# Retiming of the row-maximum pipeline in the attention phases: spread table, self-attention lead and flip placement

A Trainium2 kernel in raw Bass, reviewed for correctness before it was run.

## The reference

~~~python
import numpy as np
import jax
import jax.numpy as jnp
def _softmax(x, axis=-1):
    return jax.nn.softmax(x, axis=axis)
def _gelu(x):
    return jax.nn.gelu(x, approximate=True)
def _silu(x):
    return jax.nn.silu(x)
def _sigmoid(x):
    return jax.nn.sigmoid(x)
def _layernorm(x, axis=-1, eps=1e-05):
    m = jnp.mean(x, axis=axis, keepdims=True)
    v = jnp.var(x, axis=axis, keepdims=True)
    return (x - m) / jnp.sqrt(v + eps)
def _scatter_add(tgt, idx, src, axis=0):
    return tgt.at[idx].add(src)
def _segment_sum(src, seg, n):
    return jax.ops.segment_sum(src, seg, n)
kernel_name = 'mk_xattn_seq_d2_seqx_r4_44d6f7'
def setup_inputs(seed: int=0):
    np.random.seed(seed)
    _w = jnp.asarray
    def _rec_inputs():
        import jax
        import jax.numpy as jnp
        _rk = jax.random.key(seed)
        x = -0.0001548 + 1 * jax.random.normal(jax.random.fold_in(_rk, 1), (2, 512, 320), jnp.float32)
        _lenS = 512 - jax.random.randint(jax.random.fold_in(_rk, 7), (2,), 0, max(1, 512 // 4) + 1, jnp.int32)
        _lenS2 = 1024 - jax.random.randint(jax.random.fold_in(_rk, 8), (2,), 0, max(1, 1024 // 4) + 1, jnp.int32)
        _ctx_768P = jax.random.normal(jax.random.fold_in(_rk, 11), (2, 16, 192), jnp.float32)
        _ctx_768c = jax.random.dirichlet(jax.random.fold_in(_rk, 511), 0.3 * jnp.ones((16,), jnp.float32), (2, 1024))
        _ctx_768t = jnp.einsum('bsk,bkd->bsd', _ctx_768c, _ctx_768P)
        _ctx_768t = _ctx_768t * jax.lax.rsqrt(jnp.mean(jnp.square(_ctx_768t)) + 1e-12) * 0.953939
        ctx_768 = 0.00141353 + 0.998943 * (_ctx_768t + 0.3 * jax.random.normal(jax.random.fold_in(_rk, 611), (2, 1024, 192), jnp.float32))
        return (x, ctx_768)
    x, ctx_768 = _rec_inputs()
    def _L0_xattn_setup():
        import jax, jax.numpy as jnp
        import numpy as np
        HEADS = 8
        NUM_TOKENS = 4
        CROSS_ATTENTION_DIM = 192
        def _mha(q, k, v, heads=HEADS):
            B, Sq, H = q.shape
            Sk = k.shape[1]
            d = H // heads
            qh = q.reshape(B, Sq, heads, d).transpose(0, 2, 1, 3)
            kh = k.reshape(B, Sk, heads, d).transpose(0, 2, 1, 3)
            vh = v.reshape(B, Sk, heads, d).transpose(0, 2, 1, 3)
            scores = jnp.einsum('bhqd,bhkd->bhqk', qh, kh) * jnp.asarray(d, q.dtype) ** (-0.5)
            probs = jax.nn.softmax(scores, axis=-1)
            out = jnp.einsum('bhqk,bhkd->bhqd', probs, vh)
            return out.transpose(0, 2, 1, 3).reshape(B, Sq, H)
        key = jax.random.key(seed)
        ks = jax.random.split(key, 10)
        B, S, H, CAD, T = (4, 256, 320, CROSS_ATTENTION_DIM, NUM_TOKENS)
        sc = 0.02
        return {'hidden_states': jax.random.normal(ks[0], (B, S, H), jnp.float32), 'encoder_hidden_states': jax.random.normal(ks[1], (B, 77 + T, CAD), jnp.float32), 'Wq': jax.random.normal(ks[2], (H, H), jnp.float32) * sc, 'Wk': jax.random.normal(ks[3], (CAD, H), jnp.float32) * sc, 'Wv': jax.random.normal(ks[4], (CAD, H), jnp.float32) * sc, 'Wq_ca': jax.random.normal(ks[5], (T, H), jnp.float32) * sc, 'Wk_ca': jax.random.normal(ks[6], (CAD, H), jnp.float32) * sc, 'Wv_ca': jax.random.normal(ks[7], (CAD, H), jnp.float32) * sc, 'Wout': jax.random.normal(ks[8], (H, H), jnp.float32) * sc, 'b_out': jnp.zeros((H,), jnp.float32)}
    _L0_xattn_all = _L0_xattn_setup()
    _L0_xattn_in = {k: v for k, v in _L0_xattn_all.items() if k in ('Wq', 'Wk', 'Wv', 'Wq_ca', 'Wk_ca', 'Wv_ca', 'Wout', 'b_out')}
    del _L0_xattn_all
    def _L1_xattn_setup():
        import jax, jax.numpy as jnp
        import numpy as np
        D = 320
        H = 20
        DH = D // H
        CTX = 192
        FF_IN = 4 * D
        EPS = 1e-05
        def _ln(x, g, b):
            m = jnp.mean(x, axis=-1, keepdims=True)
            v = jnp.mean(jnp.square(x - m), axis=-1, keepdims=True)
            return (x - m) * jax.lax.rsqrt(v + EPS) * g + b
        def _attn(x, ctx, wq, wk, wv, wo, bo, heads):
            b, n, _ = x.shape
            j = ctx.shape[1]
            dh = wq.shape[1] // heads
            scale = dh ** (-0.5)
            q = (x @ wq).reshape(b, n, heads, dh).transpose(0, 2, 1, 3)
            k = (ctx @ wk).reshape(b, j, heads, dh).transpose(0, 2, 1, 3)
            v = (ctx @ wv).reshape(b, j, heads, dh).transpose(0, 2, 1, 3)
            sim = jnp.einsum('bhid,bhjd->bhij', q, k) * scale
            a = jax.nn.softmax(sim, axis=-1)
            out = jnp.einsum('bhij,bhjd->bhid', a, v)
            out = out.transpose(0, 2, 1, 3).reshape(b, n, heads * dh)
            return out @ wo + bo
        key = jax.random.key(seed)
        ks = jax.random.split(key, 24)
        r = lambda k, shp, s: jax.random.normal(k, shp, dtype=jnp.float32) * s
        d = {'x': r(ks[0], (8, 256, D), 1.0), 'context': r(ks[1], (8, 77, CTX), 1.0), 'heads': H, 'n1_g': jnp.ones((D,), jnp.float32), 'n1_b': jnp.zeros((D,), jnp.float32), 'q1': r(ks[2], (D, D), D ** (-0.5)), 'k1': r(ks[3], (D, D), D ** (-0.5)), 'v1': r(ks[4], (D, D), D ** (-0.5)), 'o1_w': r(ks[5], (D, D), D ** (-0.5)), 'o1_b': jnp.zeros((D,), jnp.float32), 'n2_g': jnp.ones((D,), jnp.float32), 'n2_b': jnp.zeros((D,), jnp.float32), 'q2': r(ks[6], (D, D), D ** (-0.5)), 'k2': r(ks[7], (CTX, D), CTX ** (-0.5)), 'v2': r(ks[8], (CTX, D), CTX ** (-0.5)), 'o2_w': r(ks[9], (D, D), D ** (-0.5)), 'o2_b': jnp.zeros((D,), jnp.float32), 'n3_g': jnp.ones((D,), jnp.float32), 'n3_b': jnp.zeros((D,), jnp.float32), 'ff_w1': r(ks[10], (D, 2 * FF_IN), D ** (-0.5)), 'ff_b1': jnp.zeros((2 * FF_IN,), jnp.float32), 'ff_w2': r(ks[11], (FF_IN, D), FF_IN ** (-0.5)), 'ff_b2': jnp.zeros((D,), jnp.float32)}
        return d
    _L1_xattn_all = _L1_xattn_setup()
    _L1_xattn_in = {k: v for k, v in _L1_xattn_all.items() if k in ('n1_g', 'n1_b', 'q1', 'k1', 'v1', 'o1_w', 'o1_b', 'n2_g', 'n2_b', 'q2', 'k2', 'v2', 'o2_w', 'o2_b', 'n3_g', 'n3_b', 'ff_w1', 'ff_b1', 'ff_w2', 'ff_b2')}
    del _L1_xattn_all
    return {'x': x, 'ctx_768': ctx_768, 'L0_xattn_Wq': _L0_xattn_in['Wq'], 'L0_xattn_Wk': _L0_xattn_in['Wk'], 'L0_xattn_Wv': _L0_xattn_in['Wv'], 'L0_xattn_Wq_ca': _L0_xattn_in['Wq_ca'], 'L0_xattn_Wk_ca': _L0_xattn_in['Wk_ca'], 'L0_xattn_Wv_ca': _L0_xattn_in['Wv_ca'], 'L0_xattn_Wout': _L0_xattn_in['Wout'], 'L0_xattn_b_out': _L0_xattn_in['b_out'], 'L1_xattn_n1_g': _L1_xattn_in['n1_g'], 'L1_xattn_n1_b': _L1_xattn_in['n1_b'], 'L1_xattn_q1': _L1_xattn_in['q1'], 'L1_xattn_k1': _L1_xattn_in['k1'], 'L1_xattn_v1': _L1_xattn_in['v1'], 'L1_xattn_o1_w': _L1_xattn_in['o1_w'], 'L1_xattn_o1_b': _L1_xattn_in['o1_b'], 'L1_xattn_n2_g': _L1_xattn_in['n2_g'], 'L1_xattn_n2_b': _L1_xattn_in['n2_b'], 'L1_xattn_q2': _L1_xattn_in['q2'], 'L1_xattn_k2': _L1_xattn_in['k2'], 'L1_xattn_v2': _L1_xattn_in['v2'], 'L1_xattn_o2_w': _L1_xattn_in['o2_w'], 'L1_xattn_o2_b': _L1_xattn_in['o2_b'], 'L1_xattn_n3_g': _L1_xattn_in['n3_g'], 'L1_xattn_n3_b': _L1_xattn_in['n3_b'], 'L1_xattn_ff_w1': _L1_xattn_in['ff_w1'], 'L1_xattn_ff_b1': _L1_xattn_in['ff_b1'], 'L1_xattn_ff_w2': _L1_xattn_in['ff_w2'], 'L1_xattn_ff_b2': _L1_xattn_in['ff_b2']}
def reference(x, ctx_768, L0_xattn_Wq, L0_xattn_Wk, L0_xattn_Wv, L0_xattn_Wq_ca, L0_xattn_Wk_ca, L0_xattn_Wv_ca, L0_xattn_Wout, L0_xattn_b_out, L1_xattn_n1_g, L1_xattn_n1_b, L1_xattn_q1, L1_xattn_k1, L1_xattn_v1, L1_xattn_o1_w, L1_xattn_o1_b, L1_xattn_n2_g, L1_xattn_n2_b, L1_xattn_q2, L1_xattn_k2, L1_xattn_v2, L1_xattn_o2_w, L1_xattn_o2_b, L1_xattn_n3_g, L1_xattn_n3_b, L1_xattn_ff_w1, L1_xattn_ff_b1, L1_xattn_ff_w2, L1_xattn_ff_b2):
    import jax
    import jax.numpy as jnp
    def _L0_xattn_ref(hidden_states, encoder_hidden_states, Wq, Wk, Wv, Wq_ca, Wk_ca, Wv_ca, Wout, b_out):
        import jax, jax.numpy as jnp
        import numpy as np
        HEADS = 8
        NUM_TOKENS = 4
        CROSS_ATTENTION_DIM = 192
        def _mha(q, k, v, heads=HEADS):
            B, Sq, H = q.shape
            Sk = k.shape[1]
            d = H // heads
            qh = q.reshape(B, Sq, heads, d).transpose(0, 2, 1, 3)
            kh = k.reshape(B, Sk, heads, d).transpose(0, 2, 1, 3)
            vh = v.reshape(B, Sk, heads, d).transpose(0, 2, 1, 3)
            scores = jnp.einsum('bhqd,bhkd->bhqk', qh, kh) * jnp.asarray(d, q.dtype) ** (-0.5)
            probs = jax.nn.softmax(scores, axis=-1)
            out = jnp.einsum('bhqk,bhkd->bhqd', probs, vh)
            return out.transpose(0, 2, 1, 3).reshape(B, Sq, H)
        residual = hidden_states
        unet_size = residual.shape[1]
        end_pos = encoder_hidden_states.shape[1] - NUM_TOKENS
        enc = encoder_hidden_states[:, :end_pos, :]
        ca = encoder_hidden_states[:, end_pos:, :]
        query = hidden_states @ Wq
        keyt = enc @ Wk
        valt = enc @ Wv
        hs = _mha(query, keyt, valt)
        ca_q1 = jnp.einsum('btc,th->bch', ca, Wq_ca)
        indices = np.linspace(0, CROSS_ATTENTION_DIM - 1, unet_size).astype(np.int64)
        ca_q1 = ca_q1[:, indices, :]
        ca_hs1 = _mha(ca_q1, residual, residual)
        ca_q2 = ca_hs1 @ Wq
        ca_k2 = ca @ Wk_ca
        ca_v2 = ca @ Wv_ca
        ca_hs2 = _mha(ca_q2, ca_k2, ca_v2)
        out = hs + ca_hs2
        out = out @ Wout + b_out
        out = out + residual
        return out
    def _L1_xattn_ref(x, context, heads, n1_g, n1_b, q1, k1, v1, o1_w, o1_b, n2_g, n2_b, q2, k2, v2, o2_w, o2_b, n3_g, n3_b, ff_w1, ff_b1, ff_w2, ff_b2):
        import jax, jax.numpy as jnp
        import numpy as np
        D = 320
        H = 20
        DH = D // H
        CTX = 192
        FF_IN = 4 * D
        EPS = 1e-05
        def _ln(x, g, b):
            m = jnp.mean(x, axis=-1, keepdims=True)
            v = jnp.mean(jnp.square(x - m), axis=-1, keepdims=True)
            return (x - m) * jax.lax.rsqrt(v + EPS) * g + b
        def _attn(x, ctx, wq, wk, wv, wo, bo, heads):
            b, n, _ = x.shape
            j = ctx.shape[1]
            dh = wq.shape[1] // heads
            scale = dh ** (-0.5)
            q = (x @ wq).reshape(b, n, heads, dh).transpose(0, 2, 1, 3)
            k = (ctx @ wk).reshape(b, j, heads, dh).transpose(0, 2, 1, 3)
            v = (ctx @ wv).reshape(b, j, heads, dh).transpose(0, 2, 1, 3)
            sim = jnp.einsum('bhid,bhjd->bhij', q, k) * scale
            a = jax.nn.softmax(sim, axis=-1)
            out = jnp.einsum('bhij,bhjd->bhid', a, v)
            out = out.transpose(0, 2, 1, 3).reshape(b, n, heads * dh)
            return out @ wo + bo
        h1 = _ln(x, n1_g, n1_b)
        x = _attn(h1, h1, q1, k1, v1, o1_w, o1_b, heads) + x
        h2 = _ln(x, n2_g, n2_b)
        x = _attn(h2, context, q2, k2, v2, o2_w, o2_b, heads) + x
        h3 = _ln(x, n3_g, n3_b)
        proj = h3 @ ff_w1 + ff_b1
        a, g = jnp.split(proj, 2, axis=-1)
        ff = a * jax.nn.gelu(g, approximate=False) @ ff_w2 + ff_b2
        return ff + x
    x = _L0_xattn_ref(x, ctx_768, L0_xattn_Wq, L0_xattn_Wk, L0_xattn_Wv, L0_xattn_Wq_ca, L0_xattn_Wk_ca, L0_xattn_Wv_ca, L0_xattn_Wout, L0_xattn_b_out)
    x = _L1_xattn_ref(x, ctx_768, 20, L1_xattn_n1_g, L1_xattn_n1_b, L1_xattn_q1, L1_xattn_k1, L1_xattn_v1, L1_xattn_o1_w, L1_xattn_o1_b, L1_xattn_n2_g, L1_xattn_n2_b, L1_xattn_q2, L1_xattn_k2, L1_xattn_v2, L1_xattn_o2_w, L1_xattn_o2_b, L1_xattn_n3_g, L1_xattn_n3_b, L1_xattn_ff_w1, L1_xattn_ff_b1, L1_xattn_ff_w2, L1_xattn_ff_b2)
    return x
_drawn_inputs = setup_inputs
def setup_inputs(seed=0):
    import zlib
    import numpy as np
    out = dict(_drawn_inputs(seed))
    spreads = {'L0_xattn_b_out': (0.0, 0.1),
     'L1_xattn_n1_g': (1.0, 0.2),
     'L1_xattn_n1_b': (0.0, 0.1),
     'L1_xattn_o1_b': (0.0, 0.1),
     'L1_xattn_n2_g': (1.0, 0.2),
     'L1_xattn_n2_b': (0.0, 0.387),
     'L1_xattn_o2_b': (0.0, 0.1),
     'L1_xattn_n3_g': (1.0, 0.2),
     'L1_xattn_n3_b': (0.0, 0.1),
     'L1_xattn_ff_b1': (0.0, 0.1),
     'L1_xattn_ff_b2': (0.0, 0.1)}
    factors = {'L0_xattn_Wq': 8.0, 'L0_xattn_Wk': 8.0, 'L0_xattn_Wq_ca': 43.706, 'L0_xattn_Wk_ca': 26.742}
    for name, (base, spread) in spreads.items():
        noise = np.random.default_rng([zlib.crc32(name.encode()), seed]).standard_normal(out[name].shape)
        drawn = base * np.exp(spread * noise) if base else spread * noise
        out[name] = jnp.asarray(drawn.astype(out[name].dtype))
    for name, factor in factors.items():
        out[name] = (out[name] * factor).astype(out[name].dtype)
    return out
~~~

## The kernel before

This version passed the check below.

Parts that the change does not touch are left out, as marked.

~~~python
import numpy as np
import concourse.bass as bass
from concourse import mybir
F32 = mybir.dt.float32
F32R = mybir.dt.float32r
ALU = mybir.AluOpType
ACT = mybir.ActivationFunctionType
AX = mybir.AxisListType
B, SQ, D = 2, 512, 320
SK, DC = 1024, 192
TOK = B * SQ
TT = TOK // 128
FTILES = [(0, 128), (128, 128), (256, 64)]
KF = len(FTILES)
CT, CP = 2, 96
NCA = 4
UQ = DC
H0, D0 = 8, 40
H1, D1 = 20, 16
FF = 4 * D
FT = FF // 128
EPS = 1e-5
RING = 4
PRING = 4
SBANKS = (4, 5, 6)
SPREAD = {1: ((0, 3), (3, 4)), 2: ((0, 1), (1, 2), (2, 4))}
OBANK = 7
class Attention:
    def __init__(self, name, heads, d, width, terms_q, terms_k, nq, qt, keys, lead):
        self.name, self.heads, self.d = name, heads, d
        self.width = width
        self.g = 128 // width
        self.pairs = self.g // 2
        self.groups = B * heads // self.g
        self.terms_q, self.terms_k = terms_q, terms_k
        self.rows = max(96, d * len(terms_q))
        self.nq, self.qt, self.nqt = nq, qt, nq // qt
        self.keys = keys
        self.kt = -(-keys // 128)
        self.size = [min(128, keys - 128 * t) for t in range(self.kt)]
        self.chunks = [(c, min(512, keys - c)) for c in range(0, keys, 512)]
        self.items = [(j, q, c) for j in range(self.g) for q in range(self.nqt) for c in range(len(self.chunks))]
        self.per_step = len(self.items) // self.kt
        self.lead = lead
        self.cols = self.g * self.nqt
        self.scale = float(d) ** -0.5
        self.shift = 2
        self.loops = (self.groups - 2) // 3
        assert self.kt < lead < 2 * self.kt + 1 and len(self.items) % self.kt == 0
HH_L = (0, 0, 1)
H_LH = (0, 1, 0)
HHLL = (0, 0, 1, 1)
HLHL = (0, 1, 0, 1)
A_MAIN = Attention("main", H0, D0, 64, HH_L, H_LH, SQ, 128, SK - NCA, 13)
A_CA = Attention("ca", H0, D0, 64, HH_L, H_LH, UQ, 96, SQ, 6)
A_SELF = Attention("self", H1, D1, 32, HHLL, HLHL, SQ, 128, SQ, 7)
A_CROSS = Attention("cross", H1, D1, 32, HHLL, HLHL, SQ, 128, SK, 12)
class At:
    def __init__(self, loop, off):
        self.loop, self.off = loop, off
        self.slot = off % 3
    def plus(self, k):
        return At(self.loop, self.off + k)
    def times(self, per, k=0):
        return self.loop * (3 * per) + (self.off * per + k)
    def turn(self, per, k=0):
        return self.loop * per + ((self.off // 3 + 1) * per + k)
def build(nc, ins, out_dram):
    at = [16512]
    def place(name, shape, dt=F32, offset=None):
        size = int(np.prod(shape[1:])) * 4
        if offset is None:
            offset = at[0]
            at[0] += -(-size // 32) * 32
        return nc.alloc_sbuf_tensor_at(name, shape, dt, offset=offset)
    def region(size):
        start = at[0]
        at[0] += size
        return start
    ident = place("ident", [128, 128])
    params = place("params", [128, 38])
    brows = place("brows", [128, 4, D])
    onehot = place("onehot", [CP, 2, SQ])
    hmask = place("hmask", [128, KF, H0 * NCA])
    w_s0 = place("w_s0", [128, KF, D])
    w_s1 = place("w_s1", [128, KF, D])
    w_s2 = place("w_s2", [128, KF, D])
    w_pad_a = place("w_pad_a", [128, 5, D])
    w_pad_b = place("w_pad_b", [128, 5, D])
    act_t = place("act_t", [128, KF, TOK])
    resid = place("resid", [128, TT, D])
    r1 = region(max(16384 + 4 * 2560 + 2 * 2560, 20480 + 6144))
    ctx_t = place("ctx_t", [CP, CT, B * SK], offset=r1)
    w_k0 = place("w_k0", [CP, CT, D], offset=r1 + 16384)
    w_v0 = place("w_v0", [CP, CT, D], offset=r1 + 18944)
    w_k2 = place("w_k2", [CP, CT, D], offset=r1 + 21504)
    w_v2 = place("w_v2", [CP, CT, D], offset=r1 + 24064)
    w_kca = place("w_kca", [CP, CT, D], offset=r1 + 26624)
    w_vca = place("w_vca", [CP, CT, D], offset=r1 + 29184)
    out_t = place("out_t", [128, 10, SQ], offset=r1)
    ca_t = place("ca_t", [128, 8, UQ], offset=r1 + 20480)
    r2 = region(3 * 8192 + 3 * 16384 + 3 * 4096 + PRING * 4096)
    q_st = [place(f"q_st{s}", [128, 2048], F32R, offset=r2 + 8192 * s) for s in range(3)]
    k_st = [place(f"k_st{s}", [128, 4096], F32R, offset=r2 + 24576 + 16384 * s) for s in range(3)]
    v_st = [place(f"v_st{s}", [128, 8, 128], F32, offset=r2 + 73728 + 4096 * s) for s in range(3)]
    probs = place("probs", [128, PRING, 2, SQ], F32, offset=r2 + 86016)
    w_ff1 = place("w_ff1", [128, KF, 2 * FF], F32, offset=r2)
    w_ff2 = place("w_ff2", [128, FT, D], F32, offset=r2 + 30720)
    ff_t = place("ff_t", [128, FT, TOK], F32, offset=r2 + 43520)
    gelu = place("gelu", [128, 2, SQ], F32, offset=r2 + 84480)
    split = place("split", [128, RING, 2, SQ], F32R, offset=r2 + 86016)
    r4 = region(4096)
    vpad0 = place("vpad0", [128, 2, H0, 64], offset=r4)
    ep3 = place("ep3", [32, B, SQ], offset=r4)
    vpad1 = place("vpad1", [128, 2, H1, 32])
    maxp = place("maxp", [128, 3, 32])
    negm = place("negm", [128, 3, 16])
    msplit = place("msplit", [16, 3, 2, 128], F32R)
    r5 = region(2048)
    turned = place("turned", [128, SQ], offset=r5)
    back = place("back", [128, SQ])
    recip = place("recip", [128, 32])
    ca_nat = place("ca_nat", [NCA, B, DC], offset=r5)
    r6 = region(2560)
    xhat = place("xhat", [128, 2, D], offset=r6)
    wqca = place("wqca", [NCA, D], offset=r6)
    q2t = place("q2t", [128, KF, UQ], offset=r6)
    stats = place("stats", [128, 6])
    mv = place("mv", [128, TT, 2])
    rstd = place("rstd", [128, TT])
    std = place("std", [128, TT])
    eps = place("eps", [128, 1])
    kbd = place("kbd", [128, B, KF, H0, NCA])
    vbd = place("vbd", [128, B, KF, H0, NCA])
    vw = place("vw", [32, B, D], offset=r1 + 26624)
    p3 = place("p3", [CP, B, 2, 32], offset=r1 + 29184)
    s3 = place("s3", [CP, 2, 32], offset=r1 + 29696)
    assert at[0] <= 229344, at[0]
    PS = nc.alloc_psum_tensor("PS", [128, 8, 512], F32)
    def dram(name, shape):
        return nc.dram_tensor(name, shape, F32, kind="Internal").ap()
    q0_d, x0_d = dram("q0_d", [2, B * D, SQ]), dram("x0_d", [2, B * D, SQ])
    k0_d, cq_d = dram("k0_d", [2, B * D, SK]), dram("cq_d", [2, B * D, UQ])
    q1_d, k1_d = dram("q1_d", [2, B * D, SQ]), dram("k1_d", [2, B * D, SQ])
    q2_d, k2_d = dram("q2_d", [2, B * D, SQ]), dram("k2_d", [2, B * D, SK])
    v0_d, vx_d = dram("v0_d", [8, 128, 8, 128]), dram("vx_d", [8, 128, 4, 128])
    v1_d, v2_d = dram("v1_d", [10, 128, 4, 128]), dram("v2_d", [10, 128, 8, 128])
    count = [0]
    def sem(name):
        count[0] += 1
        return nc.alloc_semaphore(name)
    loads = {
        "a": [(act_t, "x_t"), (w_s0, "Wq")],
        "c": [(ctx_t, "ctx_t"), (w_k0, "Wk"), (wqca, "Wq_ca"), (ca_nat, "ca"), (w_v0, "Wv"), (resid, "x")],
        "b": [(w_k2, "k2"), (w_v2, "v2"), (w_kca, "Wk_ca"), (w_vca, "Wv_ca"), (w_s1, "Wout"),
              (hmask, "hmask"), (ident, "ident"), (onehot, "onehot"),
              (params, "params"), (w_pad_a, "Wout_g"), (w_pad_b, "Wq_g"), (w_s2, "v1")],
    }
    loaded_a, loaded_c, loaded_b = sem("loaded_a"), sem("loaded_c"), sem("loaded_b")
    ALL_A, ALL_C, ALL_B = 16 * len(loads["a"]), 16 * len(loads["c"]), 16 * (len(loads["b"]) + 1)
    def rows_of(dst, b, m, c, n):
        f0, fn = FTILES[m]
        return dst[:, b * D + f0:b * D + f0 + fn, c:c + n].rearrange("t f n -> f t n")
    def feat_job(w, parts, ktiles, src, m, b, c, n, dst):
        f0, fn = FTILES[m]
        return dict(kind="s", mm=[(w[0:p, k, f0:f0 + fn], src(k, p)) for k, p in zip(range(ktiles), parts)],
                    m=fn, n=n, src=None, dst=rows_of(dst, b, m, c, n))
    XP = [128, 128, 64]
    CPS = [CP, CP]
    def x_cols(b):
        return lambda k, p: act_t[0:p, k, b * SQ:(b + 1) * SQ]
    def c_cols(b, c):
        return lambda k, p: ctx_t[0:p, k, b * SK + c:b * SK + c + 512]
    def v_job(mm, layer, dst, b, t):
        return dict(kind="v", mm=mm, layer=layer, src=None,
                    dst=dst[b * (4 if layer == 0 else 5):(b + 1) * (4 if layer == 0 else 5), :, t, :]
                    .rearrange("g p c -> p g c"))
    C_FROM = 2 * B * KF
    B_FROM = C_FROM + B * (2 * KF + KF + 8 + 4)
    def first_jobs():
        jobs = []
        for b in range(B):
            jobs += [feat_job(w_s0, XP, KF, x_cols(b), m, b, 0, SQ, q0_d) for m in range(KF)]
            jobs += [dict(kind="s", mm=None, m=FTILES[m][1], n=SQ, src=x_cols(b)(m, FTILES[m][1]),
                          dst=rows_of(x0_d, b, m, 0, SQ)) for m in range(KF)]
        for b in range(B):
            for c in (0, 512):
                jobs += [feat_job(w_k0, CPS, CT, c_cols(b, c), m, b, c, 512, k0_d) for m in range(KF)]
            jobs += [dict(kind="s", mm=[(wqca[:, FTILES[m][0]:FTILES[m][0] + FTILES[m][1]], ca_nat[:, b, :])],
                          m=FTILES[m][1], n=UQ, src=None, dst=rows_of(cq_d, b, m, 0, UQ)) for m in range(KF)]
            for t in range(8):
                jobs.append(v_job([(ctx_t[0:CP, k, b * SK + t * 128:b * SK + t * 128 + 128], w_v0[0:CP, k, :])
                                   for k in range(CT)], 0, v0_d, b, t))
            for t in range(4):
                j = v_job(None, 0, vx_d, b, t)
                j["src"] = resid[:, b * 4 + t, :]
                jobs.append(j)
        for b in range(B):
            for c in (0, 512):
                jobs += [feat_job(w_k2, CPS, CT, c_cols(b, c), m, b, c, 512, k2_d) for m in range(KF)]
            for t in range(8):
                jobs.append(v_job([(ctx_t[0:CP, k, b * SK + t * 128:b * SK + t * 128 + 128], w_v2[0:CP, k, :])
                                   for k in range(CT)], 1, v2_d, b, t))
        return jobs
    def self_jobs():
        jobs = []
# ... lines 207 to 216 left out
    class Projection:
        def __init__(self, name, jobs):
            self.jobs, ns, nv, nm = [], 0, 0, 0
            for at_, j in enumerate(jobs):
                j["at"] = at_
                if j["kind"] == "s":
                    j["i"], ns = ns, ns + 1
                    if j["mm"]:
                        nm += 1
                        j["mm_count"] = nm
                else:
                    j["i"], nv = nv, nv + 1
                    if j["mm"]:
# ... lines 230 to 239 left out
        def wait_stored(self, eng):
            for s in range(RING):
                n = len(range(s, self.ns, RING))
                if n:
                    eng.wait_ge(self.stored[s], 16 * n)
            for s in range(2):
                n = len(range(s, self.nv, 2))
                if n:
                    eng.wait_ge(self.vstored[s], 16 * n)
# ... lines 249 to 255 left out
    def inputs_in(eng, ph, j):
        if ph is first:
            if j["at"] == C_FROM:
                eng.wait_ge(loaded_c, ALL_C)
            if j["at"] == B_FROM:
                eng.wait_ge(loaded_b, ALL_B)
    def pe_projection(pe, ph):
        for j in ph.jobs:
            inputs_in(pe, ph, j)
            if not j["mm"]:
                continue
            if j["kind"] == "s":
                if j["i"] >= RING:
                    pe.wait_ge(ph.low, j["i"] - RING + 1)
                o = split_bank(j)
            else:
                if j["i"] >= 2:
                    pe.wait_ge(ph.padded, j["i"] - 2 + 1)
                o = value_bank(j)
            for k, (w, a) in enumerate(j["mm"]):
                mm = nc.tensor.matmul(o, w, a, start=(k == 0), stop=(k == len(j["mm"]) - 1))
            mm.then_inc(ph.product, 1)
    def act_projection(act, ph):
        for j in ph.jobs:
# ... lines 280 to 283 left out
            if j["kind"] == "s":
                if i >= RING:
                    act.wait_ge(ph.stored[i % RING], 16 * (i // RING))
                nc.scalar.copy(split[0:j["m"], i % RING, 0, 0:j["n"]],
                               split_bank(j) if j["mm"] else j["src"]).then_inc(ph.high, 1)
            else:
                if i >= 2:
                    act.wait_ge(ph.vstored[i % 2], 16 * (i // 2))
                s = value_bank(j) if j["mm"] else j["src"]
                if j["layer"] == 0:
                    v = s.rearrange("p (h d) -> p h d", d=D0)
                    nc.scalar.copy(vpad0[:, i % 2, :, 0:31], v[:, :, 0:31])
                    nc.scalar.copy(vpad0[:, i % 2, :, 32:41], v[:, :, 31:40]).then_inc(ph.padded, 1)
                else:
                    nc.scalar.copy(vpad1[:, i % 2, :, 0:D1],
                                   s.rearrange("p (h d) -> p h d", d=D1)).then_inc(ph.padded, 1)
    def dve_projection(dve, ph):
        for j in ph.jobs:
            if j["kind"] == "s":
                i = j["i"]
                dve.wait_ge(ph.high, i + 1)
                nc.vector.tensor_tensor(split[0:j["m"], i % RING, 1, 0:j["n"]],
                                        split_bank(j) if j["mm"] else j["src"],
                                        split[0:j["m"], i % RING, 0, 0:j["n"]].bitcast(F32),
                                        ALU.subtract).then_inc(ph.low, 1)
    def sp_projection(sp, ph):
        for j in ph.jobs:
            i = j["i"]
            if j["kind"] == "s":
                sp.wait_ge(ph.low, i + 1)
                sp.dma_start(j["dst"], split[0:j["m"], i % RING, :, 0:j["n"]].bitcast(F32)).then_inc(
                    ph.stored[i % RING], 16)
            else:
                sp.wait_ge(ph.padded, i + 1)
                pad = vpad0 if j["layer"] == 0 else vpad1
                sp.dma_start(j["dst"], pad[:, i % 2, :, :].rearrange("p h w -> p (h w)").rearrange(
                    "p (g c) -> p g c", c=128)).then_inc(ph.vstored[i % 2], 16)
    for a, (qd, kd, vd, dest) in ((A_MAIN, (q0_d, k0_d, v0_d, out_t)), (A_CA, (cq_d, x0_d, vx_d, ca_t)),
                                  (A_SELF, (q1_d, k1_d, v1_d, out_t)), (A_CROSS, (q2_d, k2_d, v2_d, out_t))):
        a.qd, a.kd, a.vd, a.dest = qd, kd, vd, dest
        n = a.name
        a.qk_loaded = [sem(f"{n}_qk_loaded{s}") for s in range(3)]
        a.v_loaded = [sem(f"{n}_v_loaded{s}") for s in range(3)]
        a.m_loaded = [sem(f"{n}_m_loaded{s}") for s in range(3)]
        a.score = sem(f"{n}_score")
        a.score_free = sem(f"{n}_score_free")
        a.neg_ready = sem(f"{n}_neg_ready")
        a.m_high = sem(f"{n}_m_high")
        a.pair = sem(f"{n}_pair")
        a.exp = sem(f"{n}_exp")
        a.used = sem(f"{n}_used")
        a.out_read = sem(f"{n}_out_read")
        a.norm = sem(f"{n}_norm")
        a.out_back = sem(f"{n}_out_back")
        a.out_done = sem(f"{n}_out_done")
    A_MAIN.ones, A_SELF.ones = sem("main_ones"), sem("self_ones")
    def q_view(a, s):
        return q_st[s][:, 0:a.g * a.nq].rearrange("p (j n) -> p j n", j=a.g)
    def k_view(a, s):
        kw = SK if a.keys > SQ else SQ
        return k_st[s][:, 0:a.g * kw].rearrange("p (j n) -> p j n", j=a.g)
    def item_index(a, g, i):
        if isinstance(g.loop, int) and g.loop * 3 + g.off == 0:
            return i, i % 3
        k = i - 1 + (1 if i >= a.per_step else 0)
        per = len(a.items) + 1
        return g.times(per, k), (g.off * per + k) % 3
    def flip_index(a, g):
        per = len(a.items) + 1
        last = isinstance(g.loop, int) and g.loop * 3 + g.off == a.groups - 1
        k = per - 1 + (0 if last else a.per_step)
        return g.times(per, k), (g.off * per + k) % 3
    def max_step(a, g, t):
        n = g.loop * 3 + g.off if isinstance(g.loop, int) else None
        ended = g.plus(-1) if t == 0 and n != 0 and (n is None or n <= a.groups) else None
        if n is not None and n >= a.groups:
            return (ended if n == a.groups else None), []
        return ended, [(i, a.items[i]) for i in range(t * a.per_step, (t + 1) * a.per_step)]
    def ahead(a, g, t):
        return g.plus((t + a.lead) // a.kt), (t + a.lead) % a.kt
    def run_groups(eng, a, body):
        with eng.Fori(0, a.loops) as r:
            for u in range(3):
                body(At(r, u))
        for n in range(3 * a.loops, a.groups):
            body(At(n // 3, n % 3))
    def sp_attention(sp, a, before, previous):
        before.wait_stored(sp)
        if a is A_MAIN:
            sp.wait_ge(a.ones, 1)
        if a is A_SELF:
            sp.wait_ge(a.ones, 2)
        kw = SK if a.keys > SQ else SQ
        rows = a.g * a.d
        def load_qk(g):
            r0 = g.times(rows)
            s = g.slot
            for t, part in enumerate(a.terms_q):
                sp.dma_start(q_view(a, s)[t * a.d:(t + 1) * a.d, :, :].bitcast(F32),
                             a.qd[part, bass.ds(r0, rows), 0:a.nq].rearrange("(j d) n -> d j n", j=a.g)).then_inc(
                    a.qk_loaded[s], 16)
            for t, part in enumerate(a.terms_k):
                sp.dma_start(k_view(a, s)[t * a.d:(t + 1) * a.d, :, :].bitcast(F32),
                             a.kd[part, bass.ds(r0, rows), 0:kw].rearrange("(j d) n -> d j n", j=a.g)).then_inc(
                    a.qk_loaded[s], 16)
        def load_v(g):
            n = g.times(1)
            sp.dma_start(v_st[g.slot][:, 0:a.kt, :],
                         a.vd[bass.ds(n, 1), :, 0:a.kt, :].rearrange("o p t c -> (o p) t c")).then_inc(
                a.v_loaded[g.slot], 16)
        def load_m(g):
            sp.wait_ge(a.score_free, 3 + flip_index(a, g)[0] + 1)
            for part in range(2):
                sp.dma_start(q_st[g.slot][a.rows + part:a.rows + part + 1, 0:a.g * a.nq].bitcast(F32).rearrange(
                    "o (c n) -> o c n", n=a.qt), msplit[0:a.cols, g.slot, part, 0:a.qt].bitcast(F32)).then_inc(
                    a.m_loaded[g.slot], 16)
        for n in range(3):
            if previous is not None:
                last = max(x for x in range(previous.groups) if x % 3 == n) + 1
                steps = previous.kt * previous.pairs
                sp.wait_ge(previous.pair, last * steps)
            load_qk(At(n // 3, n % 3))
            if previous is not None:
                sp.wait_ge(previous.used, PRING + last * steps)
            load_v(At(n // 3, n % 3))
        load_m(At(0, 0))
        def body(g):
            load_m(g.plus(1))
            sp.wait_ge(a.pair, g.times(a.kt * a.pairs, a.kt * a.pairs))
            load_qk(g.plus(3))
            sp.wait_ge(a.used, g.times(a.kt * a.pairs, PRING + a.kt * a.pairs))
            load_v(g.plus(3))
        loops = (a.groups - 3) // 3
        with sp.Fori(0, loops) as r:
            for u in range(3):
                body(At(r, u))
        for n in range(3 * loops, a.groups - 1):
            if n + 3 < a.groups:
                body(At(n // 3, n % 3))
            else:
                load_m(At((n + 1) // 3, (n + 1) % 3))
    def pe_attention(pe, a):
        steps = a.kt * a.pairs
        pe.sem_inc(a.used, PRING)
        def item(g, i, j, q, c):
            k, bank = item_index(a, g, i)
            if i == 0:
                pe.wait_ge(a.qk_loaded[g.slot], g.turn(16 * 2 * len(a.terms_q)))
            pe.wait_ge(a.score_free, k + 1)
            c0, cn = a.chunks[c]
            nc.tensor.matmul(PS[0:a.qt, SBANKS[bank], 0:cn],
                             q_view(a, g.slot)[0:a.rows, j, q * a.qt:(q + 1) * a.qt],
                             k_view(a, g.slot)[0:a.rows, j, c0:c0 + cn],
                             start=True, stop=True).then_inc(a.score, 1)
        def flip(ended):
            k, bank = flip_index(a, ended)
            pe.wait_ge(a.neg_ready, ended.times(1, 1))
            pe.wait_ge(a.score_free, k + 1)
            nc.tensor.transpose(PS[0:a.cols, SBANKS[bank], 0:a.qt],
                                negm[0:a.qt, ended.slot, 0:a.cols],
                                ident[0:a.qt, 0:a.qt]).then_inc(a.score, 1)
        def maxima(g, t, lo=0, hi=4):
            ended, items = max_step(a, g, t)
            n = len(items)
            for i, jqc in items[-(-lo * n // 4):-(-hi * n // 4)]:
                item(g, i, *jqc)
            if ended is not None and hi == 4:
                flip(ended)
        def scores(g, t, p):
            sz = a.size[t]
            if t == 0 and p == 0:
                pe.wait_ge(a.m_loaded[g.slot], g.turn(32))
            q = g.times(steps, t * a.pairs + p)
            bank = 2 * ((g.off * steps + t * a.pairs + p) % 2)
            pe.wait_ge(a.exp, q + 1)
            for half in range(2):
                j = 2 * p + half
                mm = nc.tensor.matmul(PS[0:sz, bank + half, 0:a.nq],
                                      k_view(a, g.slot)[0:a.rows + 2, j, t * 128:t * 128 + sz],
                                      q_view(a, g.slot)[0:a.rows + 2, j, :], start=True, stop=True)
            mm.then_inc(a.pair, 1)
        def values(g, t, p):
            sz, w = a.size[t], a.width
            if t == 0 and p == 0:
                pe.wait_ge(a.v_loaded[g.slot], g.turn(16))
                pe.wait_ge(a.out_read, g.times(1, 1))
            q = g.times(steps, t * a.pairs + p)
            slot = (g.off * steps + t * a.pairs + p) % PRING
            pe.wait_ge(a.exp, q + 3)
            for half in range(2):
                j = 2 * p + half
                mm = nc.tensor.matmul(PS[w * j:w * j + w, OBANK, 0:a.nq],
                                      v_st[g.slot][0:sz, t, w * j:w * j + w],
                                      probs[0:sz, slot, half, 0:a.nq],
                                      start=(t == 0), stop=(t == a.kt - 1), tile_position=(0, w * j))
            mm.then_inc(a.used, 1)
        for x in range(a.lead):
            maxima(At(x // a.kt // 3, x // a.kt % 3), x % a.kt)
        for p in range(a.pairs):
            scores(At(0, 0), 0, p)
        def body(g):
            last = isinstance(g.loop, int) and g.loop * 3 + g.off == a.groups - 1
            for t in range(a.kt):
                for p in range(a.pairs):
                    if t + 1 < a.kt:
                        scores(g, t + 1, p)
                    elif not last:
                        scores(g.plus(1), 0, p)
                    maxima(*ahead(a, g, t), *SPREAD[a.pairs][p])
                for p in range(a.pairs):
                    values(g, t, p)
                maxima(*ahead(a, g, t), *SPREAD[a.pairs][-1])
        run_groups(pe, a, body)
    def act_attention(act, a):
        act.sem_inc(a.exp, 2)
        def body(g):
            steps = a.kt * a.pairs
            for t in range(a.kt):
                for p in range(a.pairs):
                    x = g.off * steps + t * a.pairs + p
                    q = g.times(steps, t * a.pairs + p)
                    act.wait_ge(a.pair, q + 1)
                    act.wait_ge(a.used, q + 1)
                    nc.scalar.activation(probs[0:a.size[t], x % PRING, :, 0:a.nq],
                                         PS[0:a.size[t], 2 * (x % 2):2 * (x % 2) + 2, 0:a.nq],
                                         ACT.Exp, scale=a.scale).then_inc(a.exp, 1)
        run_groups(act, a, body)
    def dve_attention(dve, a):
        steps = a.kt * a.pairs
        nch = len(a.chunks)
        dve.sem_inc(a.score_free, 3)
        dve.sem_inc(a.out_read, 1)
        dve.sem_inc(a.out_back, 1)
        def maxima(g, t, normalising=None, done=0):
            ended, items = max_step(a, g, t)
            if ended is not None:
                k = item_index(a, ended, len(a.items) - 1)[0]
                dve.wait_ge(a.score_free, 3 + k + 1)
                nc.vector.tensor_reduce(negm[0:a.qt, ended.slot, 0:a.cols],
                                        maxp[0:a.qt, ended.slot, 0:a.cols * nch].rearrange("p (c k) -> p c k", k=nch),
                                        AX.X, ALU.max, negate=True).then_inc(a.neg_ready, 1)
            for n, (i, (j, q, c)) in enumerate(items):
                k, bank = item_index(a, g, i)
                dve.wait_ge(a.score, k + 1)
                nc.vector.tensor_reduce(maxp[0:a.qt, g.slot, i:i + 1], PS[0:a.qt, SBANKS[bank], 0:a.chunks[c][1]],
                                        AX.X, ALU.max).then_inc(a.score_free, 1)
                if normalising is not None:
                    normalise(normalising, done + n)
            if ended is not None:
                k, bank = flip_index(a, ended)
                dve.wait_ge(a.score, k + 1)
                src = PS[0:a.cols, SBANKS[bank], 0:a.qt]
                nc.vector.tensor_copy(msplit[0:a.cols, ended.slot, 0, 0:a.qt], src).then_inc(a.m_high, 1)
                dve.wait_ge(a.m_high, ended.times(1, 1))
                nc.vector.tensor_tensor(msplit[0:a.cols, ended.slot, 1, 0:a.qt], src,
                                        msplit[0:a.cols, ended.slot, 0, 0:a.qt].bitcast(F32),
                                        ALU.subtract).then_inc(a.score_free, 1)
            return done + len(items) if normalising is not None else 0
        def normalise(g, part):
            view = turned[:, 0:a.nq].rearrange("p (b r) -> p b r", r=32)
            if part == 0:
                dve.wait_ge(a.used, g.times(steps, PRING + steps))
                dve.wait_ge(a.out_back, g.times(1, 1))
                nc.vector.transpose(turned[:, 0:a.nq], PS[:, OBANK, 0:a.nq]).then_inc(a.out_read, 1)
            elif part == 1:
                dve.wait_ge(a.out_read, g.times(1, 2))
                nc.vector.reciprocal(recip[:, 0:a.nq // 32], view[:, :, 31]).then_inc(a.norm, 1)
            elif part == 2:
                dve.wait_ge(a.norm, g.times(2, 1))
                nc.vector.tensor_tensor(view, view, recip[:, 0:a.nq // 32].rearrange("p (b o) -> p b o", o=1)
                                        .to_broadcast([128, a.nq // 32, 32]), ALU.mult).then_inc(a.norm, 1)
            elif part == 3:
                dve.wait_ge(a.norm, g.times(2, 2))
                dve.wait_ge(a.out_done, g.times(1, 1))
                nc.vector.transpose(back[:, 0:a.nq], turned[:, 0:a.nq]).then_inc(a.out_back, 1)
        for x in range(a.lead + a.shift):
            maxima(At(x // a.kt // 3, x // a.kt % 3), x % a.kt)
        def body(g):
            done = 0
            for t in range(a.kt):
                if t < a.kt - a.shift:
                    maxima(*ahead(a, g, t + a.shift))
                else:
                    done = maxima(*ahead(a, g, t + a.shift), normalising=g, done=done)
            for part in range(done, 4):
                normalise(g, part)
        run_groups(dve, a, body)
    def pool_outputs(pool, a):
        pool.sem_inc(a.out_done, 1)
        def body(g):
            pool.wait_ge(a.out_back, g.times(1, 2))
            nc.gpsimd.tensor_copy(a.dest[:, bass.ds(g.times(1), 1), 0:a.nq],
                                  back[:, 0:a.nq].rearrange("p (o n) -> p o n", o=1)).then_inc(a.out_done, 1)
        run_groups(pool, a, body)
        pool.wait_ge(a.out_done, 1 + a.groups)
    def pool_rows(pool, a):
        filled = a.d * len(a.terms_q)
        for s in range(3):
            m = nc.gpsimd.memset(k_st[s][96:128, :].bitcast(F32), 1.0)
        m.then_inc(a.ones, 1)
        pool.wait_ge(a.ones, 1)
        if filled < 96:
            for s in range(3):
                nc.gpsimd.memset(k_st[s][filled:96, :].bitcast(F32), 0.0)
                m = nc.gpsimd.memset(q_st[s][filled:96, :].bitcast(F32), 0.0)
            m.then_inc(a.ones, 1)
            pool.wait_ge(a.ones, 2)
    ca_prod, ca_evac = sem("ca_prod"), sem("ca_evac")
    ca_chain = sem("ca_chain")
    ca_ready = sem("ca_ready")
    def pe_ca_weights(pe):
        pe.wait_ge(first.low, first.ns)
        pe.wait_ge(first.padded, first.nv)
        for b in range(B):
            for i, w in enumerate((w_kca, w_vca)):
                for m, (f0, fn) in enumerate(FTILES):
                    for k in range(CT):
# ... lines 601 to 691 left out
    def pe_join(pe, jn, a):
# ... lines 693 to 695 left out
        def product(t):
# ... lines 697 to 699 left out
            for g in range(jn.groups):
                mm = nc.tensor.matmul(PS[:, t % 4, 0:D], out_t[:, b * jn.groups + g, c:c + 128], jn.w[:, g, :],
                                      start=(g == 0), stop=(g == jn.groups - 1 and not jn.ca))
            if jn.ca:
                mm = nc.tensor.matmul(PS[:, t % 4, 0:D], ep3[:, b, c:c + 128], vw[:, b, :], start=False, stop=True)
# ... lines 705 to 795 left out
    with block:
        @block.sync
        def _(sp):
# ... lines 799 to 805 left out
            sp_projection(sp, first)
            sp_attention(sp, A_MAIN, first, None)
            sp.wait_ge(ca_evac, 6)
            for dst, name in ((w_s0, "q1"), (w_s1, "k1")):
# ... lines 810 to 817 left out
            sp.dma_start(w_s0[:], ins["q2"]).then_inc(loaded_b, 16)
            sp_attention(sp, A_SELF, selfp, A_CA)
            sp_projection(sp, crossp)
            sp_attention(sp, A_CROSS, crossp, A_SELF)
            sp.wait_ge(A_CROSS.out_done, 1 + A_CROSS.groups)
            sp.dma_start(w_ff1[:], ins["ff_w1"]).then_inc(ff_loaded, 16)
# ... lines 824 to 829 left out
        def _(pe):
# ... lines 831 to 843 left out
            pe.wait_ge(selfp.padded, selfp.nv)
            pe_attention(pe, A_SELF)
            pe_join(pe, join1, A_SELF)
            pe.wait_ge(loaded_b, ALL_B + 16 * 5)
            pe.wait_ge(join1.ready, TT)
# ... lines 849 to 854 left out
        def _(act):
# ... lines 856 to 863 left out
            act_projection(act, selfp)
            act_attention(act, A_SELF)
            act_join(act, join1)
            act_projection(act, crossp)
# ... lines 868 to 871 left out
        def _(dve):
# ... lines 873 to 880 left out
            dve_projection(dve, selfp)
            dve_attention(dve, A_SELF)
            dve_join(dve, join1)
            dve_projection(dve, crossp)
# ... lines 885 to 888 left out
        def _(pool):
# ... lines 890 to 903 left out
            pool.wait_ge(A_CA.pair, A_CA.groups * A_CA.kt * A_CA.pairs)
            pool_rows(pool, A_SELF)
            pool.wait_ge(join0.normed, TT)
            pool_bias(pool, join1)
            pool_outputs(pool, A_SELF)
            pool.wait_ge(join1.normed, TT)
            pool_bias(pool, join2)
# ... lines 911 to 915 left out
def kernel(**inputs):
# ... lines 917 to 919 left out
    from concourse.bass_utils import run_bass_kernel_spmd as _run
    i = {k: _np.asarray(v) for k, v in inputs.items()}
    def tiles(a, p=128):
        n = -(-a.shape[0] // p)
# ... lines 924 to 944 left out
    for h in range(H0):
        mask[h * D0:(h + 1) * D0, h] = 1.0
    cols = [tiles(i[L1 + n][:, None])[:, :, 0] for n in ("n1_g", "n1_b", "n2_g", "n2_b", "n3_g", "n3_b", "ff_b1")]
    feed = {
        "x_t": tiles(x.T), "x": tiles(x), "ctx_t": tiles(ctx.T, CP),
# ... lines 950 to 955 left out
        "k2": tiles(i[L1 + "k2"], CP), "v2": tiles(i[L1 + "v2"], CP),
        "o1_g": by_group(i[L1 + "o1_w"], H1, D1, 32), "o2_g": by_group(i[L1 + "o2_w"], H1, D1, 32),
        "ff_w1": tiles(i[L1 + "ff_w1"]), "ff_w2": tiles(i[L1 + "ff_w2"]),
        "params": _np.concatenate(cols, axis=1),
# ... lines 960 to 964 left out
    for name, a in feed.items():
        a = _np.ascontiguousarray(a)
        arrays[f"in_{name}"] = a
        args[name] = nc.dram_tensor(f"in_{name}", a.shape, _mybir.dt.from_np(a.dtype), kind="ExternalInput").ap()
    out = nc.dram_tensor("out_0", (TOK, D), _mybir.dt.float32, kind="ExternalOutput").ap()
# ... lines 970 to 973 left out
~~~

## The change

The row-maximum matmuls run ahead of the main score matmuls, and their results must be transposed, split and loaded back as two extra query rows before a group's scores can start. The change gives self-attention one more step of lead, so a group's maxima are ready three steps before its first score instead of two. It also changes how a step's maximum matmuls are interleaved with the score and value matmuls of two-pair phases. Where a step has no maximum matmuls left, the closing transpose is issued in the first part of that step rather than the last.

~~~diff
--- before.py
+++ after.py
@@ -22,9 +22,9 @@
 EPS = 1e-5
 RING = 4
 PRING = 4
 SBANKS = (4, 5, 6)
-SPREAD = {1: ((0, 3), (3, 4)), 2: ((0, 1), (1, 2), (2, 4))}
+SPREAD = {1: ((0, 3), (3, 4)), 2: ((0, 1), (1, 3), (3, 4))}
 OBANK = 7
 class Attention:
     def __init__(self, name, heads, d, width, terms_q, terms_k, nq, qt, keys, lead):
         self.name, self.heads, self.d = name, heads, d
@@ -52,9 +52,9 @@
 HHLL = (0, 0, 1, 1)
 HLHL = (0, 1, 0, 1)
 A_MAIN = Attention("main", H0, D0, 64, HH_L, H_LH, SQ, 128, SK - NCA, 13)
 A_CA = Attention("ca", H0, D0, 64, HH_L, H_LH, UQ, 96, SQ, 6)
-A_SELF = Attention("self", H1, D1, 32, HHLL, HLHL, SQ, 128, SQ, 7)
+A_SELF = Attention("self", H1, D1, 32, HHLL, HLHL, SQ, 128, SQ, 8)
 A_CROSS = Attention("cross", H1, D1, 32, HHLL, HLHL, SQ, 128, SK, 12)
 class At:
     def __init__(self, loop, off):
         self.loop, self.off = loop, off
@@ -443,12 +443,12 @@
                                 negm[0:a.qt, ended.slot, 0:a.cols],
                                 ident[0:a.qt, 0:a.qt]).then_inc(a.score, 1)
         def maxima(g, t, lo=0, hi=4):
             ended, items = max_step(a, g, t)
-            n = len(items)
-            for i, jqc in items[-(-lo * n // 4):-(-hi * n // 4)]:
+            start, stop = -(-lo * len(items) // 4), -(-hi * len(items) // 4)
+            for i, jqc in items[start:stop]:
                 item(g, i, *jqc)
-            if ended is not None and hi == 4:
+            if ended is not None and (hi == 4 if items else lo == 0):
                 flip(ended)
         def scores(g, t, p):
             sz = a.size[t]
             if t == 0 and p == 0:
~~~

## The check

The check is the build for the chip, then a run in the instruction-level simulator with its race detector on. The run must end, and the outputs must be finite and agree with the reference within bounds. The ways it can end:

A. it passes
B. a data race: two accesses to the same memory (SBUF, PSUM or DRAM) that nothing orders, a PSUM bank conflict among them
C. a semaphore race: a wait that different increments can meet, or an increment or clear that is not ordered with a wait and can change what the wait sees
D. deadlock or hang: instructions wait on each other for ever, whether the build finds the cycle, the simulator stops, or the run times out
E. NaN or inf turns up in an output or on the way
F. wrong values: finite, but they differ from the reference by more than the check allows
G. a read of memory that was never written or still holds another tile's data, or an access out of bounds
H. the build refuses the kernel: no space, an operand or instruction that the hardware rules do not allow, or a check of the builder such as low-precision accumulation
I. the chip stops the program with an error

## The review, before the run

**Geometry.** `A_SELF` has g=4, pairs=2, kt=4, 16 items, per_step=4, 10 groups and `loops`=2. The assertion `kt < lead < 2 * kt + 1` reads 4 < 8 < 9. With lead 8, PE body g step t works on group g+2 step t. DVE, with `shift` 2, works in body g on (g+2,2), (g+2,3), (g+3,0), (g+3,1). The dynamic loops cover groups 0–5, so they reach at most group 7 on PE and 8 on DVE. The "last group" and "past the end" cases therefore stay in static code.

**Event order and banks.** For group n ≥ 1, items 0–3 have index 17n−1..17n+2, the flip of n−1 has 17n+3, and items 4–15 have 17n+4..17n+15. The slices become [0:1], [1:3], [3:4], and with items present the flip still comes at `hi == 4`, after item 3. PE order equals index order, so `score_free >= k+1` still protects the three banks. The last flip is 9·17+16 = 169, after item 168, with nothing between them.

**Tightest place: the end of self-attention.** DVE body 7, t=2 calls maxima for group 10 step 0, with no items and ended=9. It posts `neg_ready`, then waits for flip 9 before any `normalise(7, …)`, because normalising inside `maxima` happens per item. PE reaches that flip in body 8, t=0. `values(8,0,0)` there waits `out_read` ≥ 9, which is `normalise(7,0)`.
- A flip left at `hi == 4` would come after those values and close a cycle.
- The new `lo == 0` rule puts it after `scores(8,1,0)` and before the values.
- That score needs `exp` ≥ 67, so activation q=64, which needs `used` ≥ 65. All of group 7's values are issued, so `used` reaches 68.
- The flip needs `neg_ready` ≥ 10 and `score_free` ≥ 170. DVE supplies both without waiting on PE again.
- Parts (1,3) and (3,4) have lo ≠ 0, so the flip is issued once.

**Steady state.** DVE runs `normalise(g,0)` after item 0 of (g+3,0). PE issues that item in body g+1, t=0, p=0, before `values(g+1,0)`. Items 1 and 2 also precede the values and need only events freed earlier. Item 3 and the flip follow them. `normalise` waits for group g's values, already issued, and for Pool's copy of group g−1.

**Loads.** PE body g+1, t=0 needs `load_qk(g+3)`. SP body g first does `load_m(g+1)`, whose flip is in PE body g, t=0. It then waits for group g's pairs, whose last is in PE body g, t=2, and loads. The wait on `used` comes later. There is no cycle, only a possible bubble.

**Buffer reuse.**
- `q_st`/`k_st` slot g%3 is reloaded only after `a.pair` covers group g, whose items are earlier on PE.
- `msplit` slot e is rewritten by flip e+3. PE issues that after `scores(e,0)` waited on `m_loaded`, so the DMA has read it.
- `negm` and `maxp` are reused three groups later, behind DVE's wait on the flip.
- Rows 96 and 97 of `q_st` are outside the `0:a.rows` that the items read.

**Other phases under the new flip rule.** Each pair below is DVE's and PE's place for the last flip.
- Main: body 6 t=1, body 6 t=3.
- CA: body 6 t=0, body 6 t=2.
- Cross: body 8 t=2, body 8 t=4.

In each, the previous group's normalisation is complete before DVE waits. Cross has four items per step, so its new slices keep item 0 before the values too.

**Prologue.** PE runs 8 steps and DVE 10. DVE's extra steps (2,0) and (2,1) are fed by PE body 0. The first values there pass on the initial `out_read` increment, and group 2 is among the three initial loads.

**PSUM.** The Trainium skill's PSUM page says two engines must not touch one bank and quadrant together. Banks 4–6 stay guarded by `score`/`score_free`, and bank 7 by `used`/`out_read`.

**Numerics and operands.** Every matmul keeps its operands, shapes and dtypes. No allocation changes.

The place that deserves least trust is the empty-step flip against `out_read` in self-attention body 8. It closes.

Chances: A 92%, B 1.5%, C 1%, D 4%, E 0.3%, F 0.5%, G 0.3%, H 0.3%, I 0.1%.

Forecast: A.

## The result

The version passed the check.

## An earlier try

An earlier version of this change deadlocked:

~~~text
DeadlockException: Deadlock detected!
simulate(): machine quiescent with 6 timeline(s) still parked — deadlock:
  core 0 I-2088: parked on SemWait { wait: SyncWait { sync_type: semaphore, id: 169, ant_name: Some("ca_out_read"), wait_mode: sem_ge_imm, wait_value: Some(7), wait_reg: None }, receive_overhead_ns: 12 }
  core 0 I-510: parked on SemWait { wait: SyncWait { sync_type: semaphore, id: 163, ant_name: Some("ca_score_free"), wait_mode: sem_ge_imm, wait_value: Some(43), wait_reg: None }, receive_overhead_ns: 0 }
  core 0 I-5570: parked on SemWait { wait: SyncWait { sync_type: semaphore, id: 166, ant_name: Some("ca_pair"), wait_mode: sem_ge_imm, wait_value: Some(27), wait_reg: None }, receive_overhead_ns: 4 }
  core 0 I-7190: parked on SemWait { wait: SyncWait { sync_type: semaphore, id: 162, ant_name: Some("ca_score"), wait_mode: sem_ge_reg, wait_value: None, wait_reg: Some("DVE_tmp_7187") }, receive_overhead_ns: 7 }
  core 0 I-7192: parked on DeviceAcquire { device: Engine { engine: DVE, component: WAIT_STAGE }, role: OTHER, parts: DeviceParts { mask: 65535, mode: 0 } }
[cut]
~~~

From that version to this one:

~~~diff
--- before.py
+++ after.py
@@ -17,19 +17,19 @@
 UQ = DC
 H0, D0 = 8, 40
 H1, D1 = 20, 16
 FF = 4 * D
 FT = FF // 128
 EPS = 1e-5
 RING = 4
 PRING = 4
 SBANKS = (4, 5, 6)
-SPREAD = {1: ((0, 3), (3, 4)), 2: ((0, 2), (2, 3), (3, 4))}
+SPREAD = {1: ((0, 3), (3, 4)), 2: ((0, 1), (1, 3), (3, 4))}
 OBANK = 7
 class Attention:
     def __init__(self, name, heads, d, width, terms_q, terms_k, nq, qt, keys, lead):
         self.name, self.heads, self.d = name, heads, d
         self.width = width
         self.g = 128 // width
         self.pairs = self.g // 2
         self.groups = B * heads // self.g
         self.terms_q, self.terms_k = terms_q, terms_k
@@ -46,20 +46,20 @@
         self.scale = float(d) ** -0.5
         self.shift = 2
         self.loops = (self.groups - 2) // 3
         assert self.kt < lead < 2 * self.kt + 1 and len(self.items) % self.kt == 0
 HH_L = (0, 0, 1)
 H_LH = (0, 1, 0)
 HHLL = (0, 0, 1, 1)
 HLHL = (0, 1, 0, 1)
 A_MAIN = Attention("main", H0, D0, 64, HH_L, H_LH, SQ, 128, SK - NCA, 13)
-A_CA = Attention("ca", H0, D0, 64, HH_L, H_LH, UQ, 96, SQ, 8)
-A_SELF = Attention("self", H1, D1, 32, HHLL, HLHL, SQ, 128, SQ, 7)
+A_CA = Attention("ca", H0, D0, 64, HH_L, H_LH, UQ, 96, SQ, 6)
+A_SELF = Attention("self", H1, D1, 32, HHLL, HLHL, SQ, 128, SQ, 8)
 A_CROSS = Attention("cross", H1, D1, 32, HHLL, HLHL, SQ, 128, SK, 12)
 class At:
     def __init__(self, loop, off):
         self.loop, self.off = loop, off
         self.slot = off % 3
     def plus(self, k):
         return At(self.loop, self.off + k)
     def times(self, per, k=0):
         return self.loop * (3 * per) + (self.off * per + k)
@@ -438,22 +438,22 @@
         def flip(ended):
             k, bank = flip_index(a, ended)
             pe.wait_ge(a.neg_ready, ended.times(1, 1))
             pe.wait_ge(a.score_free, k + 1)
             nc.tensor.transpose(PS[0:a.cols, SBANKS[bank], 0:a.qt],
                                 negm[0:a.qt, ended.slot, 0:a.cols],
                                 ident[0:a.qt, 0:a.qt]).then_inc(a.score, 1)
         def maxima(g, t, lo=0, hi=4):
             ended, items = max_step(a, g, t)
-            n = len(items)
-            for i, jqc in items[-(-lo * n // 4):-(-hi * n // 4)]:
+            start, stop = -(-lo * len(items) // 4), -(-hi * len(items) // 4)
+            for i, jqc in items[start:stop]:
                 item(g, i, *jqc)
-            if ended is not None and hi == 4:
+            if ended is not None and (hi == 4 if items else lo == 0):
                 flip(ended)
         def scores(g, t, p):
             sz = a.size[t]
             if t == 0 and p == 0:
                 pe.wait_ge(a.m_loaded[g.slot], g.turn(32))
             q = g.times(steps, t * a.pairs + p)
             bank = 2 * ((g.off * steps + t * a.pairs + p) % 2)
             pe.wait_ge(a.exp, q + 1)
             for half in range(2):
~~~

## Which parts matter

Each of these was run through the same check:

- the change without its part at lines 26 to 26 (from `SPREAD = {1: ((0, 3), (3, 4)), 2: ((0, 1), (1, 2), (2, 4))}`) of the kernel before: passed the check
- the change without its part at lines 56 to 56 (from `A_SELF = Attention("self", H1, D1, 32, HHLL, HLHL, SQ, 128, SQ, 7)`) of the kernel before: passed the check
- the change without its part at lines 447 to 450 (from `n = len(items)`) of the kernel before: deadlocked ("DeadlockException: Deadlock detected! / simulate(): machine quiescent with 10 timeline(s) still parked — deadlock: /   core 0 I-3050: parked on SemWait { wait: SyncWait { sync_type: semaphore, id: 189, ant_name: Some("self_out_read"), wait_mode: sem_ge_imm, wait_value: Some(9), wait_reg: None }, receive_overhead_ns: 12 }")

## Why

**The riskiest place is the end of self-attention, with lead 8.**
- DVE's shift is 2. Body 7 at t=2 calls `maxima` for group 10, step 0: no items, `ended` 9.
- With no items, no `normalise` runs inside that call. DVE posts `neg_ready` and then waits for the flip of group 9, index 9·17+16=169. Only after that call does it run `normalise(7, 0)`, which raises `out_read` to 9.
- On PE the flip belongs to body 8, t=0. In the same step `values(8,0,0)` waits for `out_read` ≥ 9.
- The line `if ended is not None and (hi == 4 if items else lo == 0):` puts the flip after `scores(8,1,0)` and before the values.
- Nothing that the flip needs comes from behind those values: `neg_ready` 10 is already posted and `score_free` is 172 against 170. The score before the flip needs `exp` 67, which group 7's values allow (`used` is 68).

**A run shows the slip.** Without lines 447–450 the kernel deadlocks with "self_out_read" parked at `Some(9)`. In code order PE's values stand before the flip there, and DVE's flip wait stands before `normalise(7, 0)`. So PE waits for DVE and DVE for PE. The excerpt names only the first parked timeline; DVE's place is counted from the code.

**Lead 7 never needed the rule.** The kernel before passed with the old flip. There, t=2 of DVE body 7 handles group 9, step 3, whose four items carry all four `normalise` parts. The empty step comes at t=3. At lead 8 = 2·kt the empty step falls on the first normalising step.

**The earlier try.** It had CA at lead 8 with the flip always at `hi == 4`.
- `ca_out_read` ≥ 7 is `values(6,0,0)`. `ca_pair` ≥ 27 is the activation of group 6, t=2. `ca_score_free` ≥ 43 is `load_m` of group 7. PE therefore stands in body 6, t=0, before the flip.
- The `ca_score` wait uses a register, so it lies in rolled code. DVE body 5, t=2 reaches group 8 of 8 groups. There `g.loop` is no integer, so `max_step` still returns an item, one that PE never issues.
- By count DVE waits for score 40 while PE has given 39. Score 40 would be the flip of group 7, behind the blocked values.
- The new flip rule alone would not have saved it (not run). The phantom item would take the flip's score, and DVE would then wait for 41 of 40.
- This version returns CA to lead 6, where rolled code stops at group 7. Self at lead 8 stops at group 8 of 0–9.

**Why `hi == 4` must stay where items exist.** In self-attention the flip has index 17n+3, after item 3. Issued after item 0 alone, it would wait for `score_free` ≥ 17n+4, which needs item 1 consumed. Item 1 would stand behind it on PE, and PE would hang (not run).

**The change to the spread table is not needed for correctness.** The version with the old `SPREAD` passed. Old and new both keep item 0 before the values, which `normalise(g, 0)` needs. A table with no item before the values would close a cycle at lead 8 (not run).

**Buffers.** Within a phase, `q_st` and `k_st` are reloaded only after `a.pair` covers the old group. `msplit` is rewritten after the flip three groups later, which PE issues after `m_loaded` was met. The race detector reported nothing in the passing runs.

**Not settled.** No timing is shown, so neither the gain nor a possible bubble on `load_qk` is known. No run shown has CA at lead 8 with the new flip rule.

## On a chip

The simulator pass leaves engine and DMA timing on a chip untried; nothing shown ran on one. The Trainium skill's PSUM page says that two engines in one bank and quadrant at once raise an error and can corrupt data. The code guards banks 4–6 with `score`/`score_free` and bank 7 with `used`/`out_read`, so by the code the order on those banks should not depend on timing.

## The review in hindsight

The review was right, and the deciding step was its trace of the end of self-attention. It placed `values(8,0,0)` at `out_read` ≥ 9 and said that a flip left at `hi == 4` would come after those values and "close a cycle". The run without the flip part parked on exactly that semaphore and value.

The second useful step was bounding the rolled loops: "at most group 7 on PE and 8 on DVE", with the past-the-end cases in static code. That bound is what CA at lead 8 broke in the earlier try.

The review also compared where DVE and PE handle the last flip in main, CA and cross, and saw that the previous group's normalisation is finished there. No real flaw shows. It treated the spread table as safe, and the run with the old table confirms that this part is not what correctness hangs on.

## What to carry to other kernels

When a software pipeline's lead changes, trace the drain as well as the steady state: a step with no items left may push the work that rode on those items behind a later wait, as happened to `normalise` here. Place each cross-engine wait in code order on both engines for that step. Also count the furthest group that a rolled loop reaches, because end-of-range tests on Python integers do not act inside it. When several parts change together, a run with each part left out shows which parts the pass depends on.
